# Padded row layout for the per-block message buffers in DRAM of a GNN scatter, sort and sum kernel

A Trainium2 kernel in raw Bass, reviewed for correctness before it was run.

## The reference

~~~python
import numpy as np
import jax
import jax.numpy as jnp
def _softmax(x, axis=-1):
    return jax.nn.softmax(x, axis=axis)
def _gelu(x):
    return jax.nn.gelu(x, approximate=True)
def _silu(x):
    return jax.nn.silu(x)
def _sigmoid(x):
    return jax.nn.sigmoid(x)
def _layernorm(x, axis=-1, eps=1e-05):
    m = jnp.mean(x, axis=axis, keepdims=True)
    v = jnp.var(x, axis=axis, keepdims=True)
    return (x - m) / jnp.sqrt(v + eps)
def _scatter_add(tgt, idx, src, axis=0):
    return tgt.at[idx].add(src)
def _segment_sum(src, seg, n):
    return jax.ops.segment_sum(src, seg, n)
kernel_name = 'mk_gnn_resnorm_d1_gnn_r8_1e75c5'
def setup_inputs(seed: int=0):
    np.random.seed(seed)
    _w = jnp.asarray
    def _rec_inputs():
        import jax
        import jax.numpy as jnp
        _gk = jax.random.key(seed)
        x = -0.000202 + 1 * jax.random.normal(jax.random.fold_in(_gk, 1), (6250, 128), jnp.float32)
        _s = jax.random.randint(jax.random.fold_in(_gk, 2), (50000,), 0, 6250, jnp.int32)
        _d = jax.random.randint(jax.random.fold_in(_gk, 3), (50000,), 0, 6250, jnp.int32)
        _loop = jnp.arange(6250, dtype=jnp.int32)
        src = jnp.concatenate([_s, _d, _loop])
        dst = jnp.concatenate([_d, _s, _loop])
        _o = jnp.argsort(dst, stable=True)
        src = src[_o]
        dst = dst[_o]
        edge_attr_128 = -4.21973e-05 + 0.999841 * jax.random.normal(jax.random.fold_in(_gk, 11), (106250, 128), jnp.float32)
        return (x, src, dst, edge_attr_128)
    x, src, dst, edge_attr_128 = _rec_inputs()
    def _L0_gnn_setup():
        import jax, jax.numpy as jnp
        import numpy as np
        N_NODES = 6250
        N_EDGES = 75000
        F = 128
        LOG2 = np.float32(np.log(2.0))
        def shifted_softplus(x):
            return jax.nn.softplus(x) - LOG2
        key = jax.random.key(seed)
        k1, k2, k3, k4, k5 = jax.random.split(key, 5)
        nodes = jax.random.normal(k1, (N_NODES, F), dtype=jnp.float32)
        edges = jax.random.normal(k2, (N_EDGES, F), dtype=jnp.float32)
        edge_index = jax.random.randint(k3, (2, N_EDGES), 0, N_NODES, dtype=jnp.int32)
        W1 = jax.random.normal(k4, (F, F), dtype=jnp.float32) * np.float32(1.0 / np.sqrt(F))
        W2 = jax.random.normal(k5, (F, F), dtype=jnp.float32) * np.float32(1.0 / np.sqrt(F))
        b1 = jnp.zeros((F,), dtype=jnp.float32)
        b2 = jnp.zeros((F,), dtype=jnp.float32)
        return {'nodes': nodes, 'edges': edges, 'edge_index': edge_index, 'W1': W1, 'b1': b1, 'W2': W2, 'b2': b2}
    _L0_gnn_all = _L0_gnn_setup()
    _L0_gnn_in = {k: v for k, v in _L0_gnn_all.items() if k in ('W1', 'b1', 'W2', 'b2')}
    del _L0_gnn_all
    return {'x': x, 'src': src, 'dst': dst, 'edge_attr_128': edge_attr_128, 'L0_gnn_W1': _L0_gnn_in['W1'], 'L0_gnn_b1': _L0_gnn_in['b1'], 'L0_gnn_W2': _L0_gnn_in['W2'], 'L0_gnn_b2': _L0_gnn_in['b2']}
def reference(x, src, dst, edge_attr_128, L0_gnn_W1, L0_gnn_b1, L0_gnn_W2, L0_gnn_b2):
    import jax
    import jax.numpy as jnp
    def _L0_gnn_ref(nodes, edges, edge_index, W1, b1, W2, b2):
        import jax, jax.numpy as jnp
        import numpy as np
        N_NODES = 6250
        N_EDGES = 75000
        F = 128
        LOG2 = np.float32(np.log(2.0))
        def shifted_softplus(x):
            return jax.nn.softplus(x) - LOG2
        x = shifted_softplus(edges @ W1 + b1)
        x = x @ W2 + b2
        receiver = edge_index[0]
        sender = edge_index[1]
        msg = nodes[sender] * x
        out = jax.ops.segment_sum(msg, receiver, num_segments=nodes.shape[0])
        return out
    edge_index = jnp.stack([src, dst])
    x = _layernorm(x + _L0_gnn_ref(x, edge_attr_128, edge_index, L0_gnn_W1, L0_gnn_b1, L0_gnn_W2, L0_gnn_b2), axis=-1)
    return x
_drawn_inputs = setup_inputs
def setup_inputs(seed=0):
    import zlib
    import numpy as np
    out = dict(_drawn_inputs(seed))
    spreads = {'L0_gnn_b1': (0.0, 0.1), 'L0_gnn_b2': (0.0, 0.1)}
    factors = {}
    for name, (base, spread) in spreads.items():
        noise = np.random.default_rng([zlib.crc32(name.encode()), seed]).standard_normal(out[name].shape)
        drawn = base * np.exp(spread * noise) if base else spread * noise
        out[name] = jnp.asarray(drawn.astype(out[name].dtype))
    for name, factor in factors.items():
        out[name] = (out[name] * factor).astype(out[name].dtype)
    return out
~~~

## The kernel before

This version passed the check below.

Parts that the change does not touch are left out, as marked.

~~~python
import math
from contextlib import ExitStack
from itertools import groupby
import numpy as np
import concourse.bass as bass
from concourse import mybir
P = 128
TILES = 4
GROUP = P * TILES
DEPTH = 4
ROUND = 4
COLS = ROUND * TILES
LN2 = math.log(2.0)
EPS = 1e-5
SPLITS = 3
BLOCKS = 49
KINDS = BLOCKS + 1
WIDTH = P + 4
CHUNKS = (52, 52, 52, 36, 16)
SIGMAS = 5.5
DRIFT = 60
FILL_ROWS = 12
ENGINES = 16
BUFFERS = 2
ITEM_TILES = 6
ITEM_BLOCKS = 4
REGIONS = 4
HOTS = 4
def gnn_program(nc, x, src, dst, edge, w1, b1, w2, b2, out):
    fp32, bf16 = mybir.dt.float32, mybir.dt.bfloat16
    i32, u16, u8 = mybir.dt.int32, mybir.dt.uint16, mybir.dt.uint8
    ALU, ACT, AX = mybir.AluOpType, mybir.ActivationFunctionType, mybir.AxisListType
    nodes, feat = x.shape
    edges = edge.shape[0]
    assert feat == P and -(-nodes // P) == BLOCKS
    groups = -(-edges // GROUP)
    whole = edges // GROUP
    assert groups == whole + 1 and sum(CHUNKS) == groups
    last_start = edges - GROUP
    repeated = whole * GROUP - last_start
    max_base = nodes - P
    late_groups = groups - P
    tail = nodes - P * (BLOCKS - 1)
    rounds = groups // ROUND
    chunk_n = len(CHUNKS)
    max_cols = max(CHUNKS) * TILES
    max_rounds = max(CHUNKS) // ROUND
    def first_group(c):
        return sum(CHUNKS[:c])
    def chunk_of(g):
        return next(c for c in range(chunk_n) if g < first_group(c + 1))
    def loops(c, b, margin):
        n0, n1 = (first_group(h) * GROUP * nodes / edges for h in (c, c + 1))
        low = max(b * P, n0 - margin if c else 0)
        return max(0, min((b + 1) * P, nodes, n1 + margin) - low)
    def share(c, b):
        n = CHUNKS[c] * GROUP - (repeated if c == chunk_n - 1 else 0)
        return n * (edges - nodes) / edges * min(P, nodes - b * P) / nodes
    def tiles_of(c, b):
        if b == BLOCKS:
            return 2 if c == chunk_n - 1 else 0
        mean = share(c, 0)
        most = mean + SIGMAS * math.sqrt(mean) + loops(c, min(b, BLOCKS - 2), DRIFT)
        return math.ceil(most / P)
    def cap(c, b):
        return P * tiles_of(c, b)
    def least(c, b):
        mean = share(c, b)
        low = max(0, mean - SIGMAS * math.sqrt(mean) + loops(c, b, -DRIFT))
        return cap(c, b) - math.ceil((cap(c, b) - low) / FILL_ROWS) * FILL_ROWS
    def extra(c):
        n = [tiles_of(c, b) for b in range(BLOCKS)]
        more = [b for b in range(BLOCKS) if n[b] > min(n)]
        assert max(n) == min(n) + 1 and more == list(range(more[0], more[0] + len(more)))
        return min(n), more[0], len(more)
    def rows_of(c):
        return sum(cap(c, b) for b in range(KINDS))
    buffer_rows = max(rows_of(c) for c in range(chunk_n))
    def chunk_row(c):
        return c % BUFFERS * buffer_rows
    def block_row(c, b):
        return chunk_row(c) + sum(cap(c, a) for a in range(b))
    sorted_rows = BUFFERS * buffer_rows + max(CHUNKS) * GROUP
    items = []
    for c in range(chunk_n):
        for k, same in groupby(range(BLOCKS), lambda b: tiles_of(c, b)):
            same = list(same)
            n = min(ITEM_TILES // k, ITEM_BLOCKS)
            items += [(c, b, min(n, same[-1] + 1 - b), k) for b in same[::n]]
    first_item = [next(i for i, item in enumerate(items) if item[0] == c) for c in range(chunk_n)]
    first_item.append(len(items))
    ctx = ExitStack()
    with ctx:
        def sb(name, shape, dtype):
            return ctx.enter_context(nc.sbuf_tensor(name, shape, dtype))
        def bank(name):
            return ctx.enter_context(nc.psum_tensor(name, [P, GROUP], fp32))
        def sem(name):
            return ctx.enter_context(nc.semaphore(name))
        def sems(name, n):
            return [sem(f"{name}{k}") for k in range(n)]
        messages = nc.dram_tensor("messages", (sorted_rows, WIDTH), fp32, kind="Internal").ap()
        dst_ids = nc.dram_tensor("dst_ids", (groups, GROUP), u8, kind="Internal").ap()
        dst_full = nc.dram_tensor("dst_full", (groups, GROUP), u16, kind="Internal").ap()
        src_ids = nc.dram_tensor("src_ids", (groups, GROUP), u16, kind="Internal").ap()
        spare = -(-(BLOCKS * P + 1 + P - nodes) // FILL_ROWS)
        table_rows = nodes + spare * FILL_ROWS
        table = nc.dram_tensor("table", (table_rows, feat), fp32, kind="Internal").ap()
        ident = sb("ident", [P, P], fp32)
        lower = sb("lower", [P, P], fp32)
        strict = sb("strict", [P, P], bf16)
        ones = sb("ones", [P, P], bf16)
        ones_f = sb("ones_f", [P, P], fp32)
        one = sb("one", [P, 1], fp32)
        eps = sb("eps", [P, 1], fp32)
        lane = sb("lane", [P, 1], fp32)
        lane_row = sb("lane_row", [P, chunk_n * P], fp32)
        kind_row = sb("kind_row", [P, KINDS], bf16)
        zeros = sb("zeros", [P, FILL_ROWS * WIDTH], fp32)
        w1_sb = sb("w1_sb", [P, P], fp32)
        w2_sb = sb("w2_sb", [P, P], fp32)
        b1_col = sb("b1_col", [P, 1], fp32)
        b1_neg = sb("b1_neg", [P, 1], fp32)
        b1_rows = sb("b1_rows", [P, P], fp32)
        b2_bc = sb("b2_bc", [P, P], fp32)
        b2_part = sb("b2_part", [P, SPLITS, P], bf16)
        b2_rest = sb("b2_rest", [P, SPLITS, P], fp32)
        b2_sum = sb("b2_sum", [P, 2, P], bf16)
        b2_rows = sb("b2_rows", [P, TILES, P], bf16)
        id_n = (P, late_groups)
        id_in = [sb(f"id_in{k}", [n, 2, GROUP], i32) for k, n in enumerate(id_n)]
        id_out = [sb(f"id_out{k}", [n, GROUP], u8) for k, n in enumerate(id_n)]
        src_f = [sb(f"src_f{k}", [n, GROUP], fp32) for k, n in enumerate(id_n)]
        repeated_ids = sb("repeated_ids", [1, repeated], i32)
        lo = sb("lo", [P, 2], fp32)
        hi = sb("hi", [P, 2], fp32)
        base_f = sb("base_f", [P, 2], fp32)
        base_diag = sb("base_diag", [P, groups], fp32)
        span = sb("span", [P, 2], fp32)
        outside = sb("outside", [P, 2], fp32)
        outside_any = sb("outside_any", [P, 1], fp32)
        base_row = sb("base_row", [1, groups], i32)
        over = sb("over", [1, chunk_n, 2 * BLOCKS], fp32)
        most_row = sb("most_row", [1, chunk_n, BLOCKS], fp32)
        least_row = sb("least_row", [1, BUFFERS, BLOCKS], fp32)
        over_any = sb("over_any", [1, 1], fp32)
        flag = sb("flag", [1, 1], i32)
        node_i = sb("node_i", [P, groups * TILES], i32)
        block_of = sb("block_of", [P, groups * TILES], bf16)
        lane_of = sb("lane_of", [P, groups * TILES], fp32)
        kind_hot = sb("kind_hot", [P, 2, max_cols * KINDS], bf16)
        by8 = sb("by8", [P, max_rounds, 8, KINDS], bf16)
        counts = sb("counts", [P, 2, max_rounds, KINDS], bf16)
        counts_so_far = sb("counts_so_far", [P, 2, max_rounds, KINDS], bf16)
        equal = sb("equal", [P, 2, max_rounds, COLS], bf16)
        earlier = sb("earlier", [P, max_rounds, COLS], bf16)
        offset = sb("offset", [P, 2, max_cols], fp32)
        chosen = sb("chosen", [P, COLS, KINDS], fp32)
        rank_sum = sb("rank_sum", [P, 2, COLS], fp32)
        row_idx = sb("row_idx", [P, groups * TILES], i32)
# ... lines 161 to 245 left out
        rstd_ready = sem("rstd_ready")
        shift_ready = sem("shift_ready")
        norm_ready = sem("norm_ready")
        out_saved = sem("out_saved")
        flag_ready = sem("flag_ready")
        g_arrived = sem("g_arrived")
        g_table_set = sem("g_table_set")
        g_ids_ready = sem("g_ids_ready")
        g_ids_saved = sem("g_ids_saved")
        g_edge_in = sem("g_edge_in")
        g_rows_in = sem("g_rows_in")
        g_cols_in = sem("g_cols_in")
        g_idx_ready = sem("g_idx_ready")
        g_gathered = sem("g_gathered")
        g_gathers_started = sem("g_gathers_started")
        g_adds_started = sem("g_adds_started")
        g_transposed = sem("g_transposed")
        g_edge_t = sem("g_edge_t")
        g_h = sem("g_h")
        g_abs = sem("g_abs")
        g_exp = sem("g_exp")
        g_log = sem("g_log")
        g_soft = sem("g_soft")
        g_w = sem("g_w")
        g_msg = sem("g_msg")
        g_src_col = sem("g_src_col")
        g_same = sem("g_same")
        g_to_trash = sem("g_to_trash")
        g_add_idx = sem("g_add_idx")
        g_comb = sem("g_comb")
        g_summed = sem("g_summed")
        g_added = sem("g_added")
        g_y_in = sem("g_y_in")
        g_stats = sem("g_stats")
        g_mean_var = sem("g_mean_var")
        g_std = sem("g_std")
        g_rstd = sem("g_rstd")
        g_shift = sem("g_shift")
        g_norm = sem("g_norm")
        g_out_saved = sem("g_out_saved")
        block = ctx.enter_context(nc.Block())
        steps = groups + 4
        loop_items = first_item[chunk_n - 1]
        item_step = []
        for c in range(chunk_n - 1):
            n = first_item[c + 1] - first_item[c]
            begin = first_group(c + 1) + 8
            stretch = CHUNKS[c + 1] - (9 if c < chunk_n - 2 else 2)
            item_step += [begin + i * stretch // n for i in range(n)]
        items_at = {s: [i for i in range(loop_items) if item_step[i] == s]
                    for s in range(steps + 8)}
        assert all(sum(items[i][2] for i in mine) <= ITEM_BLOCKS and len(mine) <= min(HOTS, REGIONS)
                   for mine in items_at.values())
        last_step = max(steps, max(item_step) + 2)
        last_n = items[-1][2]
        out_stores = len(items) - loop_items + (last_n > 1)
        def slot(g):
            return g % DEPTH, g // DEPTH
        def scattered_by(g):
            return [16 * TILES * ((g - b) // DEPTH + 1) for b in range(DEPTH)]
        def columns(c):
            return slice(first_group(c) * TILES, first_group(c + 1) * TILES)
        def hot_view(c):
            n = CHUNKS[c] * TILES
            return kind_hot[:, c % 2, 0:KINDS * n].rearrange("p (n b) -> p n b", b=KINDS)
        def out_views(b0, n):
            return out[b0 * P:(b0 + n) * P, :].rearrange("(b l) f -> l b f", l=P)
        def fills(c, rows_at_once):
            found = []
            for (low, high), same in groupby(range(BLOCKS), lambda b: (least(c, b), cap(c, b))):
                same = list(same)
                for b in same[::ENGINES]:
                    n = min(ENGINES, same[-1] + 1 - b)
                    place = messages[block_row(c, b):block_row(c, b + n), :].rearrange(
                        "(b r) w -> b r w", b=n)
                    step = rows_at_once if n > 1 else high - low
                    for r0 in range(low, high, step):
                        r1 = min(high, r0 + step)
                        found.append((
                            place[:, r0:r1, :].rearrange("b (m r) w -> b m (r w)", r=FILL_ROWS),
                            zeros[0:n, :].unsqueeze(1).broadcast_to(
                                [n, (r1 - r0) // FILL_ROWS, FILL_ROWS * WIDTH])))
            r0, r1 = chunk_row(c) + rows_of(c), chunk_row(c) + buffer_rows
            if r1 > r0:
                r = (r1 - r0) // 32
                assert r <= FILL_ROWS
                found.append((messages[r0:r1, :].rearrange("(p r) w -> p (r w)", p=32),
                              zeros[0:32, 0:r * WIDTH]))
            return found
        fills_of = [fills(c, FILL_ROWS * (4 if c else 100)) for c in range(BUFFERS)]
        def lane_parts(k):
            j0, j1 = k * P * TILES, (k * P + id_n[k]) * TILES
            both = [(c, slice(max(j0, columns(c).start), min(j1, columns(c).stop))) for c in range(chunk_n)]
            return [(c, part) for c, part in both if part.start < part.stop]
        def region_view(i):
            c, b, n, k = items[i]
            return messages[block_row(c, b):block_row(c, b + n), :].rearrange(
                "(b p k) w -> p b (k w)", b=n, p=P)
        def region_tile(i):
            c, b, n, k = items[i]
            return region[:, i % REGIONS, 0:n * k, :].rearrange("p (b k) w -> p b (k w)", b=n)
        def last_bank(i):
            return (ps_y, ps_t, ps_h[0], ps_h[1])[(i - loop_items) % 4]
        def counted_at(c):
            return first_group(c) // ROUND + 2
        def ranks_until(r):
            return r + sum(counted_at(c) < r for c in range(chunk_n))
        PIECES = 8
        piece_at = {}
        for c in range(chunk_n - 1):
            every = max(1, (CHUNKS[c] - 12) // PIECES)
            for j in range(PIECES):
                piece_at[first_group(c) + 4 + j * every] = (c + 1, j)
        @block.sync
        def _(sp):
            ids = (dst, src)
            def load_ids(k, j, arrived):
                if k == 0:
                    sp.dma_start(id_in[0][:, j, :], ids[j][0:P * GROUP].rearrange("(p e) -> p e", p=P)
                                 ).then_inc(arrived, 16)
                    return
                for p0, n in ((0, 64), (64, late_groups - 65)):
                    e0 = (P + p0) * GROUP
                    sp.dma_start(id_in[1][p0:p0 + n, j, :],
                                 ids[j][e0:e0 + n * GROUP].rearrange("(p e) -> p e", p=n)
                                 ).then_inc(arrived, 16)
                last = id_in[1][late_groups - 1:late_groups, j, :]
                if j == 0:
                    sp.dma_start(last, dst[last_start:edges].rearrange("(p e) -> p e", p=1)
                                 ).then_inc(arrived, 16)
                else:
                    sp.wait_ge(repeated_set, 1)
                    sp.dma_start(last[:, 0:repeated], repeated_ids[:, :]).then_inc(arrived, 16)
                    sp.dma_start(last[:, repeated:GROUP],
                                 src[last_start + repeated:edges].rearrange("(p e) -> p e", p=1)
                                 ).then_inc(arrived, 16)
            def save_ids(k):
                sp.wait_ge(ids_ready, k + 1)
                sp.dma_start(dst_ids[k * P:k * P + id_n[k], :], id_out[k][:, :]).then_inc(ids_saved, 16)
            def load_edges(g):
                b, rnd = slot(g)
                if g >= DEPTH:
                    sp.wait_ge(transposed, g - DEPTH + 1)
                start = last_start if g == whole else g * GROUP
                sp.dma_start(edge_sb[:, b, :, :].rearrange("p q f -> p (q f)"),
                             edge[start:start + GROUP, :].rearrange("(p q) f -> p (q f)", q=TILES)
                             ).then_inc(edge_in[b], 16)
            def load_rows(g):
                b, rnd = slot(g)
                if g >= DEPTH:
                    sp.wait_ge(onehot_ready, g - DEPTH + 1)
                if g in (0, P):
                    sp.wait_ge(ids_saved, 16 * (g // P + 1))
                sp.dma_start(id_rows[:, b, :],
                             dst_ids[g:g + 1, :].broadcast_to([P, GROUP])).then_inc(rows_in[b], 16)
            def load_window(g):
                b, rnd = slot(g)
                if g in (0, P):
                    sp.wait_ge(base_ready, g // P + 1)
                base = sp.value_load(base_row[0:1, g:g + 1], min_val=0, max_val=max_base)
                if g >= DEPTH:
                    sp.wait_ge(x_summed, g - DEPTH + 1)
                sp.dma_start(window_x[:, b, :], x[bass.ds(base, P), :]).then_inc(window_in[b], 16)
            def load_region(i):
                c = items[i][0]
# ... lines 411 to 436 left out
            for s in range(last_step):
# ... lines 438 to 452 left out
                if s >= 4 and todo:
                    c, place, zero = todo.pop(0)
                    sp.dma_start(place, zero).then_inc(prefilled[c], 16)
            assert not todo
            for i in range(loop_items, len(items)):
# ... lines 458 to 505 left out
        def _(pool):
            pool.memset(repeated_ids[:, :], BLOCKS * P).then_inc(repeated_set, 1)
            pool.memset(zeros[:, :], 0.0).then_inc(zeros_set, 1)
            pool.wait_ge(zeros_set, 1)
            for place, zero in fills_of[0]:
                pool.dma_start(place, zero).then_inc(prefilled[0], 16)
            pool.memset(ident[:, :], 0.0).then_inc(pool_const, 1)
            pool.memset(lower[:, :], 1.0).then_inc(pool_const, 1)
            pool.memset(strict[:, :], 1.0).then_inc(pool_const, 1)
            pool.iota(lane[:, :], pattern=[[0, 1]], base=0, channel_multiplier=1,
                      allow_small_or_imprecise_dtypes=True).then_inc(pool_const, 1)
            pool.iota(kind_row[:, :], pattern=[[1, KINDS]], base=0, channel_multiplier=0,
                      allow_small_or_imprecise_dtypes=True).then_inc(pool_const, 1)
            pool.iota(lane_row[:, :], pattern=[[1, chunk_n * P]], base=0, channel_multiplier=0,
# ... lines 520 to 529 left out
            for g in range(groups):
# ... lines 531 to 542 left out
                for q in range(TILES):
                    j = g * TILES + q
                    pool.indirect_dma_start(
                        out=messages,
                        out_offset=bass.IndirectOffsetOnAxis(ap=row_idx[:, j:j + 1], axis=0),
                        in_=msg[:, b, q, :], in_offset=None).then_inc(scattered[b], 16)
# ... lines 549 to 675 left out
        def _(dve):
# ... lines 677 to 690 left out
            dve.wait_ge(dve_const, 9)
            for row, of, n_chunks in ((most_row, cap, chunk_n), (least_row, least, BUFFERS)):
                for c in range(n_chunks):
                    for n, same in groupby(range(BLOCKS), lambda b: of(c, b)):
                        same = list(same)
                        done[0] += 1
                        nc.vector.memset(row[:, c, same[0]:same[-1] + 1], float(n)).then_inc(prep, 1)
            def find_base(k):
                n, g0 = id_n[k], k * P
                dve.wait_ge(dst_in[k], (16, 48)[k])
                then(nc.vector.tensor_reduce(lo[0:n, k:k + 1], id_in[k][:, 0, :], AX.X, ALU.min))
                then(nc.vector.tensor_reduce(hi[0:n, k:k + 1], id_in[k][:, 0, :], AX.X, ALU.max))
                then(nc.vector.tensor_scalar(base_f[:, k:k + 1], lo[:, k:k + 1], float(max_base), None,
                                             ALU.min))
                if k == 0:
# ... lines 706 to 710 left out
                dve.wait_ge(base_sum, k + 1)
                into = (ps_x, ps_y)[k]
                nc.vector.tensor_copy(base_row[:, g0:g0 + n], into[0:1, 0:n]).then_inc(base_ready, 1)
            def find_outside():
                then(nc.vector.tensor_tensor(span[:, :], hi[:, :], base_f[:, :], ALU.subtract))
                then(nc.vector.tensor_scalar(outside[:, :], span[:, :], float(P - 1), None, ALU.is_gt))
                nc.vector.tensor_reduce(outside_any[:, :], outside[:, :], AX.X, ALU.max
                                        ).then_inc(outside_ready, 1)
            def turn_src(k):
                n = id_n[k]
                cols = slice(k * P * TILES, (k * P + n) * TILES)
                dve.wait_ge(src_turned, k + 1)
                turned = (ps_w[0], ps_y)[k][:, :].rearrange("p (q g) -> p g q", q=TILES)[:, 0:n, :]
                then(nc.vector.tensor_copy(
                    node_i[:, cols].rearrange("p (g q) -> p g q", q=TILES), turned))
                then(nc.vector.tensor_scalar(row_idx[:, cols], node_i[:, cols], 7, None,
                                             ALU.arith_shift_right))
                then(nc.vector.tensor_copy(block_of[:, cols], row_idx[:, cols]))
                then(nc.vector.tensor_scalar(node_i[:, cols], node_i[:, cols], P - 1, None,
                                             ALU.bitwise_and))
                for c, part in lane_parts(k):
                    nc.vector.tensor_scalar(lane_of[:, part], node_i[:, part], float(c * P), None, ALU.add
                                            ).then_inc(lanes_ready, 1)
            def prepare(c, j):
                n = CHUNKS[c] * TILES
                r = n // COLS
                hots, kinds = hot_view(c), block_of[:, columns(c)]
                if j < 4:
                    j0, j1 = j * n // 4, (j + 1) * n // 4
                    nc.vector.tensor_tensor(
                        hots[:, j0:j1, :], kinds[:, j0:j1].unsqueeze(2).broadcast_to([P, j1 - j0, KINDS]),
                        kind_row[:, :].unsqueeze(1).broadcast_to([P, j1 - j0, KINDS]), ALU.is_equal
                    ).then_inc(prep, 1)
                    done[0] += 1
                elif j == 4:
                    dve.wait_ge(prep, done[0])
                    rows = hots.rearrange("p (r c) b -> p r c b", c=COLS)
                    part = by8[:, 0:r, :, :]
                    then(nc.vector.tensor_tensor(part, rows[:, :, 0:8, :], rows[:, :, 8:16, :], ALU.add))
                    then(nc.vector.tensor_tensor(part[:, :, 0:4, :], part[:, :, 0:4, :],
                                                 part[:, :, 4:8, :], ALU.add))
                    then(nc.vector.tensor_tensor(part[:, :, 0:2, :], part[:, :, 0:2, :],
                                                 part[:, :, 2:4, :], ALU.add))
                    then(nc.vector.tensor_tensor(counts[:, c % 2, 0:r, :], part[:, :, 0, :],
                                                 part[:, :, 1, :], ALU.add))
                elif j == 5:
                    then(nc.vector.memset(counts_so_far[:, c % 2, 0, :], 0.0))
                    for k in range(1, r):
                        then(nc.vector.tensor_tensor(
                            counts_so_far[:, c % 2, k, :], counts_so_far[:, c % 2, k - 1, :],
                            counts[:, c % 2, k - 1, :], ALU.add))
                else:
                    by_round = kinds.rearrange("p (r c) -> p r c", c=COLS)
                    if j == 6:
                        then(nc.vector.memset(earlier[:, 0:r, :], 0.0))
                    for d in (range(1, 8) if j == 6 else range(8, COLS)):
                        same = equal[:, d % 2, 0:r, d:COLS]
                        then(nc.vector.tensor_tensor(same, by_round[:, :, d:COLS],
                                                     by_round[:, :, 0:COLS - d], ALU.is_equal))
                        then(nc.vector.tensor_tensor(earlier[:, 0:r, d:COLS], earlier[:, 0:r, d:COLS],
                                                     same, ALU.add))
                    if j == 7:
                        k, b0, m = extra(c)
                        into = offset[:, c % 2, 0:n]
                        then(nc.vector.tensor_scalar(into, kinds, float(b0), 0.0, ALU.subtract, ALU.max))
                        then(nc.vector.tensor_scalar(into, into, float(m), float(P), ALU.min, ALU.mult))
                        then(nc.vector.tensor_tensor(into, into, earlier[:, 0:r, :].rearrange(
                            "p r c -> p (r c)"), ALU.add))
                        nc.vector.scalar_tensor_tensor(into, kinds, float(P * k), into,
                                                       ALU.mult, ALU.add).then_inc(chunk_ready, 1)
                        dve.wait_ge(chunk_ready, c + 1)
            def choose(r):
                c = chunk_of(r * ROUND)
                k = r - first_group(c) // ROUND
                dve.wait_ge(rank_ready, ranks_until(r) + 1)
                hots = hot_view(c)[:, k * COLS:(k + 1) * COLS, :]
                nc.vector.tensor_tensor(
                    chosen[:, :, :], ps_r[:, 0:KINDS].unsqueeze(1).broadcast_to([P, COLS, KINDS]),
                    hots, ALU.mult).then_inc(rank_taken, 1)
            def sum_chosen(r):
                c = chunk_of(r * ROUND)
                dve.wait_ge(rank_taken, ranks_until(r) + 1)
                nc.vector.tensor_reduce(rank_sum[:, r % 2, :], chosen[:, :, :], AX.X, ALU.add
                                        ).then_inc(rank_summed, 1)
            def place(r):
                c = chunk_of(r * ROUND)
                k = r - first_group(c) // ROUND
                dve.wait_ge(rank_summed, r + 1)
                nc.vector.scalar_tensor_tensor(
                    row_idx[:, r * COLS:(r + 1) * COLS], rank_sum[:, r % 2, :], float(chunk_row(c)),
                    offset[:, c % 2, k * COLS:(k + 1) * COLS], ALU.add, ALU.add
                ).then_inc(row_idx_ready, 1)
            def check_counts(c):
                dve.wait_ge(rank_ready, ranks_until(counted_at(c)) + 2)
                total = ps_r[0:1, 0:BLOCKS]
                if c < BUFFERS:
                    then(nc.vector.tensor_tensor(over[:, c, BLOCKS:2 * BLOCKS], total,
                                                 least_row[:, c, :], ALU.is_lt))
                nc.vector.tensor_tensor(over[:, c, 0:BLOCKS], total, most_row[:, c, :], ALU.is_gt
                                        ).then_inc(rank_taken, 1)
            find_base(0)
            turn_src(0)
            def make_bias():
                dve.wait_ge(weights_in, 64)
                then(nc.vector.tensor_scalar(b1_neg[:, :], b1_col[:, :], -1.0, None, ALU.mult))
                nc.vector.tensor_scalar(b1_rows[:, :], ones_f[:, :], b1_col[:, 0:1], -LN2,
                                        ALU.mult, ALU.add).then_inc(b1_ready, 1)
                dve.wait_ge(b2_shift, 1)
                then(nc.vector.tensor_tensor(b2_bc[:, :], ps_w[1][:, 0:P], b2_bc[:, :], ALU.add))
                rest = b2_bc[:, :]
                for k in range(SPLITS):
                    then(nc.vector.tensor_copy(b2_part[:, k, :], rest))
                    then(nc.vector.tensor_tensor(b2_rest[:, k, :], rest, b2_part[:, k, :], ALU.subtract))
                    rest = b2_rest[:, k, :]
                then(nc.vector.tensor_scalar(b2_sum[:, 0, :], b2_part[:, 0, :], ident[:, 0:1], None,
                                             ALU.mult))
                then(nc.vector.scalar_tensor_tensor(b2_sum[:, 1, :], b2_part[:, 1, :], ident[:, 1:2],
                                                    b2_sum[:, 0, :], ALU.mult, ALU.add))
                for q in range(TILES):
                    nc.vector.scalar_tensor_tensor(b2_rows[:, q, :], b2_part[:, 2, :],
                                                   ident[:, 2:3], b2_sum[:, 1, :],
                                                   ALU.mult, ALU.add).then_inc(b2_ready, 1)
            def make_onehot(g):
                b, rnd = slot(g)
                dve.wait_ge(rows_in[b], 16 * (rnd + 1))
                if g >= 2:
                    dve.wait_ge(x_summed, g - 1)
                nc.vector.tensor_scalar(onehot[:, g % 2, :], id_rows[:, b, :], lane[:, 0:1],
                                        None, ALU.is_equal).then_inc(onehot_ready, 1)
            def softplus(g):
                dve.wait_ge(log_ready, g + 1)
                if g >= 2:
                    dve.wait_ge(w_ready, g - 1)
                nc.vector.scalar_tensor_tensor(soft[:, g % 2, :], ps_h[g % 2][:, :], b1_neg[:, 0:1],
                                               softlog[:, g % 2, :], ALU.max, ALU.add
                                               ).then_inc(soft_ready, 1)
# ... lines 847 to 866 left out
            def add_y(mine, sums):
                c, b = items[mine[0]][0:2]
                n = sum(items[i][2] for i in mine)
                if mine[0] == 0:
                    dve.wait_ge(x_in, 32)
# ... lines 872 to 881 left out
            sum_chosen(0)
            place(0)
            for s in range(last_step):
                g = s - 3
# ... lines 886 to 896 left out
                if s < groups and s % ROUND == 3 and r < rounds:
                    place(r)
                if s < groups and s % ROUND == 3 and r == counted_at(chunk_of(s)):
                    check_counts(chunk_of(s))
# ... lines 901 to 969 left out
            def general_path():
                nc.vector.drain().then_inc(g_arrived, 1)
                dve.wait_ge(g_arrived, 5)
                then(nc.vector.tensor_scalar(trash_col[:, :], lane[:, :], float(BLOCKS * P + 1), None,
                                             ALU.add))
                general(0)
# ... lines 976 to 994 left out
        def _(pe):
            def sum_base(k):
                n, g0 = id_n[k], k * P
                pe.wait_ge(diag_ready, k + 1)
                into = (ps_x, ps_y)[k]
                nc.tensor.matmul(into[:, 0:n], ones_f[0:n, :], base_diag[0:n, g0:g0 + n],
                                 start=True, stop=True).then_inc(base_sum, 1)
            def turn_src(k):
                n = id_n[k]
                into = (ps_w[0], ps_y)[k]
                pe.wait_ge(src_ready, k + 1)
                if k == 1:
                    pe.wait_ge(base_ready, 2)
                for q in range(TILES):
                    last = nc.tensor.transpose(into[:, q * P:q * P + n], src_f[k][:, q::TILES],
                                               ident[0:n, 0:n])
                last.then_inc(src_turned, 1)
# ... lines 1012 to 1050 left out
            def rank(r):
# ... lines 1052 to 1055 left out
                if r:
                    pe.wait_ge(rank_taken, ranks_until(r))
                nc.tensor.matmul(ps_r[:, 0:KINDS], strict[:, :], counts[:, c % 2, k, :],
                                 start=True, stop=False)
                nc.tensor.matmul(ps_r[:, 0:KINDS], ones[:, :], counts_so_far[:, c % 2, k, :],
                                 start=False, stop=True).then_inc(rank_ready, 1)
            def count_chunk(c):
                k = CHUNKS[c] // ROUND - 1
                pe.wait_ge(rank_taken, ranks_until(counted_at(c)) + 1)
                nc.tensor.matmul(ps_r[:, 0:KINDS], ones[:, :], counts[:, c % 2, k, :],
                                 start=True, stop=False)
                nc.tensor.matmul(ps_r[:, 0:KINDS], ones[:, :], counts_so_far[:, c % 2, k, :],
                                 start=False, stop=True).then_inc(rank_ready, 1)
            def sum_block(i, into):
                _, _, n, tiles = items[i]
                pe.wait_ge(hot_ready, i + 1)
                for a in range(n):
                    for k in range(tiles):
                        last = nc.tensor.matmul(into[:, a * feat:(a + 1) * feat],
                                                hot[:, i % HOTS, a * tiles + k, :],
                                                region[:, i % REGIONS, a * tiles + k, 0:feat],
# ... lines 1077 to 1159 left out
_INPUTS = ["x", "src", "dst", "edge_attr_128", "L0_gnn_W1", "L0_gnn_b1", "L0_gnn_W2", "L0_gnn_b2"]
def kernel(**inputs):
# ... lines 1162 to 1165 left out
    for name in _INPUTS:
        a = np.ascontiguousarray(inputs[name])
        arrays[f"in_{name}"] = a
        views.append(nc.dram_tensor(f"in_{name}", a.shape, mybir.dt.from_np(a.dtype),
                                    kind="ExternalInput").ap())
    shape = np.asarray(inputs["x"]).shape
    views.append(nc.dram_tensor("out", shape, mybir.dt.float32, kind="ExternalOutput").ap())
    gnn_program(nc, *views)
    return run_bass_kernel_spmd(nc, [arrays], core_ids=[0]).results[0]["out"]
~~~

## The change

The kernel sorts edge messages into a DRAM buffer by receiver block, one fixed-capacity region per block and chunk, and later loads each region and sums it with one-hot matmuls. This version puts `GAP = 2` spare rows after every block region, so that neighbouring regions no longer abut. `rows_of`, `block_row` and the on-chip row-index formula all use the padded pitch. A new helper, `places`, gives the zero fills and the region loads a view of the `cap(c, b)` usable rows of each block.

~~~diff
--- before.py
+++ after.py
@@ -19,8 +19,9 @@
 CHUNKS = (52, 52, 52, 36, 16)
 SIGMAS = 5.5
 DRIFT = 60
 FILL_ROWS = 12
+GAP = 2
 ENGINES = 16
 BUFFERS = 2
 ITEM_TILES = 6
 ITEM_BLOCKS = 4
@@ -73,14 +74,14 @@
         more = [b for b in range(BLOCKS) if n[b] > min(n)]
         assert max(n) == min(n) + 1 and more == list(range(more[0], more[0] + len(more)))
         return min(n), more[0], len(more)
     def rows_of(c):
-        return sum(cap(c, b) for b in range(KINDS))
+        return sum(cap(c, b) + GAP for b in range(KINDS))
     buffer_rows = max(rows_of(c) for c in range(chunk_n))
     def chunk_row(c):
         return c % BUFFERS * buffer_rows
     def block_row(c, b):
-        return chunk_row(c) + sum(cap(c, a) for a in range(b))
+        return chunk_row(c) + sum(cap(c, a) + GAP for a in range(b))
     sorted_rows = BUFFERS * buffer_rows + max(CHUNKS) * GROUP
     items = []
     for c in range(chunk_n):
         for k, same in groupby(range(BLOCKS), lambda b: tiles_of(c, b)):
@@ -309,16 +310,18 @@
             n = CHUNKS[c] * TILES
             return kind_hot[:, c % 2, 0:KINDS * n].rearrange("p (n b) -> p n b", b=KINDS)
         def out_views(b0, n):
             return out[b0 * P:(b0 + n) * P, :].rearrange("(b l) f -> l b f", l=P)
+        def places(c, b, n):
+            return messages[block_row(c, b):block_row(c, b + n), :].rearrange(
+                "(b r) w -> b r w", b=n)[:, 0:cap(c, b), :]
         def fills(c, rows_at_once):
             found = []
             for (low, high), same in groupby(range(BLOCKS), lambda b: (least(c, b), cap(c, b))):
                 same = list(same)
                 for b in same[::ENGINES]:
                     n = min(ENGINES, same[-1] + 1 - b)
-                    place = messages[block_row(c, b):block_row(c, b + n), :].rearrange(
-                        "(b r) w -> b r w", b=n)
+                    place = places(c, b, n)
                     step = rows_at_once if n > 1 else high - low
                     for r0 in range(low, high, step):
                         r1 = min(high, r0 + step)
                         found.append((
@@ -338,10 +341,9 @@
             both = [(c, slice(max(j0, columns(c).start), min(j1, columns(c).stop))) for c in range(chunk_n)]
             return [(c, part) for c, part in both if part.start < part.stop]
         def region_view(i):
             c, b, n, k = items[i]
-            return messages[block_row(c, b):block_row(c, b + n), :].rearrange(
-                "(b p k) w -> p b (k w)", b=n, p=P)
+            return places(c, b, n).rearrange("b (p k) w -> p b (k w)", p=P)
         def region_tile(i):
             c, b, n, k = items[i]
             return region[:, i % REGIONS, 0:n * k, :].rearrange("p (b k) w -> p b (k w)", b=n)
         def last_bank(i):
@@ -775,9 +777,9 @@
                         then(nc.vector.tensor_scalar(into, kinds, float(b0), 0.0, ALU.subtract, ALU.max))
                         then(nc.vector.tensor_scalar(into, into, float(m), float(P), ALU.min, ALU.mult))
                         then(nc.vector.tensor_tensor(into, into, earlier[:, 0:r, :].rearrange(
                             "p r c -> p (r c)"), ALU.add))
-                        nc.vector.scalar_tensor_tensor(into, kinds, float(P * k), into,
+                        nc.vector.scalar_tensor_tensor(into, kinds, float(P * k + GAP), into,
                                                        ALU.mult, ALU.add).then_inc(chunk_ready, 1)
                         dve.wait_ge(chunk_ready, c + 1)
             def choose(r):
                 c = chunk_of(r * ROUND)
~~~

## The check

The check is the build for the chip, then a run in the instruction-level simulator with its race detector on. The run must end, and the outputs must be finite and agree with the reference within bounds. The ways it can end:

A. it passes
B. a data race: two accesses to the same memory (SBUF, PSUM or DRAM) that nothing orders, a PSUM bank conflict among them
C. a semaphore race: a wait that different increments can meet, or an increment or clear that is not ordered with a wait and can change what the wait sees
D. deadlock or hang: instructions wait on each other for ever, whether the build finds the cycle, the simulator stops, or the run times out
E. NaN or inf turns up in an output or on the way
F. wrong values: finite, but they differ from the reference by more than the check allows
G. a read of memory that was never written or still holds another tile's data, or an access out of bounds
H. the build refuses the kernel: no space, an operand or instruction that the hardware rules do not allow, or a check of the builder such as low-precision accumulation
I. the chip stops the program with an error

## The review, before the run

**Row index against layout.** `block_row` now sums `cap(c, a) + GAP`. The Vector engine computes `kinds * (P * k + GAP)`, plus `P` for each extra-tile block before this one, plus `earlier`. For kind b both give b·(128k+2) + 128·(extra blocks before b), kind 49 in the last chunk included. All values are small integers in fp32, so they are exact. Safe.

**Views.** Every group passed to `places` has one capacity: items are grouped by `tiles_of`, fills by `(least, cap)`. The row count n·(cap+2) therefore divides by n. After the slice `[:, 0:cap(c, b), :]` the splits `(p k)` and `(m r)` and the merges `(k w)` and `(r w)` are still regular strides. Safe.

**Bounds and tail fill.** Every chunk gains the same 2·50 = 100 rows, so `r1 - r0` is unchanged. Chunk 0 has 33124 rows and chunks 1 and 2 have 33252. The tail is 128 rows, r = 4, and the assert holds. `sorted_rows` grows with `buffer_rows`. Safe.

**Semaphores.** The number of fills, items and scatters is unchanged, and no wait changes in the diff. The `prefilled` counts stay as they were. A chunk's layout already differed from that of the next chunk in its buffer, so ordering cannot have relied on matching rows. SBUF, PSUM and operand shapes are untouched.

**Initialisation of `messages`.** This place deserves the least trust. Only chunks 0 and 1 are prefilled (`fills_of = [... for c in range(BUFFERS)]`). Chunks 2, 3 and 4 reuse the buffers and read all `cap` rows of each block, though their scatters fill only part. Before the change this was sound: scatters covered the rows below `least`, fills covered `least` to `cap`, and the tail fill covered the rest. Every row of a buffer had been written once. Stale rows are harmless because `lane_of` carries `c * P`, so their one-hot is zero, but they must be finite.

The new gap rows are outside that cover. `fills` uses `places`, which stops at `cap`, and no scatter index reaches them. They would be harmless if later chunks had gaps at the same rows, and they do not.

- For a 52-group chunk the mean is about 513 per block. Adding 5.5σ gives about 638, so 5 tiles, or 6 where self-loops add more than about 2.
- Chunk 0 has 6 tiles in blocks 0–12: pitch 770.
- Chunk 2 has 6 tiles in blocks 24–37. Its blocks 0–23 have 5 tiles: pitch 642.
- Chunk 0, block 4 starts at 3080. Its gap is rows 3848 and 3849.
- Chunk 2, block 5 starts at 5·642 = 3210. Those rows are its offsets 638 and 639, inside its 640-row capacity.
- Chunk 2 scatters about 513 ± 23 rows there, so they are not overwritten.

The same happens at chunk 0 block 9: row 7698 is offset 636 of chunk 2 block 11. The extra blocks of chunks 1 and 3 move too.

`region_view` for that chunk 2 item therefore loads two never-written DRAM rows, which the simulator holds as NaN. The lane column is NaN, so `is_equal` gives 0. The matmul of `hot[...]` with `region[..., 0:feat]` then forms 0·NaN = NaN. It reaches all 128 nodes of block 5, then `y`, the normalisation and `out`. Reusing the buffer does not repair this, and no visible line clears the gaps.

The root is a read of unwritten memory, but a raw DRAM read returns the fill value, so the symptom should be a NaN. A zero fill of the gaps (or fills extended to `cap + GAP`) for chunks 0 and 1 would restore the old guarantee.

Chances: A 4%, B 2%, C 1%, D 1%, E 77%, F 3%, G 10%, H 1%, I 1%.

Forecast: E

## The result

The version produced NaN or inf.

~~~text
NonfiniteError: messages has 264 nan elements, 0.3125%
~~~

## The repair

A later version passed the same check. Against the failing version:

~~~diff
--- before.py
+++ after.py
@@ -62,26 +62,27 @@
             return 2 if c == chunk_n - 1 else 0
         mean = share(c, 0)
         most = mean + SIGMAS * math.sqrt(mean) + loops(c, min(b, BLOCKS - 2), DRIFT)
         return math.ceil(most / P)
     def cap(c, b):
         return P * tiles_of(c, b)
     def least(c, b):
         mean = share(c, b)
         low = max(0, mean - SIGMAS * math.sqrt(mean) + loops(c, b, -DRIFT))
-        return cap(c, b) - math.ceil((cap(c, b) - low) / FILL_ROWS) * FILL_ROWS
+        high = cap(c, b) + GAP
+        return high - math.ceil((high - low) / FILL_ROWS) * FILL_ROWS
     def extra(c):
         n = [tiles_of(c, b) for b in range(BLOCKS)]
         more = [b for b in range(BLOCKS) if n[b] > min(n)]
         assert max(n) == min(n) + 1 and more == list(range(more[0], more[0] + len(more)))
         return min(n), more[0], len(more)
     def rows_of(c):
-        return sum(cap(c, b) + GAP for b in range(KINDS))
+        return sum(cap(c, b) + GAP * (b < BLOCKS) for b in range(KINDS))
     buffer_rows = max(rows_of(c) for c in range(chunk_n))
     def chunk_row(c):
         return c % BUFFERS * buffer_rows
     def block_row(c, b):
         return chunk_row(c) + sum(cap(c, a) + GAP for a in range(b))
     sorted_rows = BUFFERS * buffer_rows + max(CHUNKS) * GROUP
     items = []
     for c in range(chunk_n):
         for k, same in groupby(range(BLOCKS), lambda b: tiles_of(c, b)):
@@ -307,22 +308,22 @@
         def columns(c):
             return slice(first_group(c) * TILES, first_group(c + 1) * TILES)
         def hot_view(c):
             n = CHUNKS[c] * TILES
             return kind_hot[:, c % 2, 0:KINDS * n].rearrange("p (n b) -> p n b", b=KINDS)
         def out_views(b0, n):
             return out[b0 * P:(b0 + n) * P, :].rearrange("(b l) f -> l b f", l=P)
         def places(c, b, n):
             return messages[block_row(c, b):block_row(c, b + n), :].rearrange(
-                "(b r) w -> b r w", b=n)[:, 0:cap(c, b), :]
+                "(b r) w -> b r w", b=n)
         def fills(c, rows_at_once):
             found = []
-            for (low, high), same in groupby(range(BLOCKS), lambda b: (least(c, b), cap(c, b))):
+            for (low, high), same in groupby(range(BLOCKS), lambda b: (least(c, b), cap(c, b) + GAP)):
                 same = list(same)
                 for b in same[::ENGINES]:
                     n = min(ENGINES, same[-1] + 1 - b)
                     place = places(c, b, n)
                     step = rows_at_once if n > 1 else high - low
                     for r0 in range(low, high, step):
                         r1 = min(high, r0 + step)
                         found.append((
                             place[:, r0:r1, :].rearrange("b (m r) w -> b m (r w)", r=FILL_ROWS),
@@ -336,19 +337,19 @@
                               zeros[0:32, 0:r * WIDTH]))
             return found
         fills_of = [fills(c, FILL_ROWS * (4 if c else 100)) for c in range(BUFFERS)]
         def lane_parts(k):
             j0, j1 = k * P * TILES, (k * P + id_n[k]) * TILES
             both = [(c, slice(max(j0, columns(c).start), min(j1, columns(c).stop))) for c in range(chunk_n)]
             return [(c, part) for c, part in both if part.start < part.stop]
         def region_view(i):
             c, b, n, k = items[i]
-            return places(c, b, n).rearrange("b (p k) w -> p b (k w)", p=P)
+            return places(c, b, n)[:, 0:cap(c, b), :].rearrange("b (p k) w -> p b (k w)", p=P)
         def region_tile(i):
             c, b, n, k = items[i]
             return region[:, i % REGIONS, 0:n * k, :].rearrange("p (b k) w -> p b (k w)", b=n)
         def last_bank(i):
             return (ps_y, ps_t, ps_h[0], ps_h[1])[(i - loop_items) % 4]
         def counted_at(c):
             return first_group(c) // ROUND + 2
         def ranks_until(r):
             return r + sum(counted_at(c) < r for c in range(chunk_n))
~~~

## Which parts matter

Each of these was run through the same check:

- only the part of the repair at lines 71 to 71 (from `return cap(c, b) - math.ceil((cap(c, b) - low) / FILL_ROWS) * FILL_ROW`) of the failing version: was refused by the build ("ValueError: Cannot solve for m in group ["m", "r"]. input_dims = [["b"], ["m", "r"], ["w"]], input_shape = [11, 262, 132], assignments = {"r": 12} /   line 1176, in kernel: gnn_program(nc, *views) /   line 339, in gnn_program: fills_of = [fills(c, FILL_ROWS * (4 if c else 100)) for c in range(BUFFERS)]")
- only the part of the repair at lines 316 to 319 (from `"(b r) w -> b r w", b=n)[:, 0:cap(c, b), :]`) of the failing version: was refused by the build ("ValueError: Cannot solve for m in group ["m", "r"]. input_dims = [["b"], ["m", "r"], ["w"]], input_shape = [11, 254, 132], assignments = {"r": 12} /   line 1175, in kernel: gnn_program(nc, *views) /   line 338, in gnn_program: fills_of = [fills(c, FILL_ROWS * (4 if c else 100)) for c in range(BUFFERS)]")
- the repair without its part at lines 71 to 71 (from `return cap(c, b) - math.ceil((cap(c, b) - low) / FILL_ROWS) * FILL_ROW`) of the failing version: was refused by the build ("ValueError: Cannot solve for m in group ["m", "r"]. input_dims = [["b"], ["m", "r"], ["w"]], input_shape = [11, 254, 132], assignments = {"r": 12} /   line 1175, in kernel: gnn_program(nc, *views) /   line 338, in gnn_program: fills_of = [fills(c, FILL_ROWS * (4 if c else 100)) for c in range(BUFFERS)]")
- the repair without its part at lines 316 to 319 (from `"(b r) w -> b r w", b=n)[:, 0:cap(c, b), :]`) of the failing version: was refused by the build ("ValueError: Cannot solve for m in group ["m", "r"]. input_dims = [["b"], ["m", "r"], ["w"]], input_shape = [11, 262, 132], assignments = {"r": 12} /   line 1176, in kernel: gnn_program(nc, *views) /   line 339, in gnn_program: fills_of = [fills(c, FILL_ROWS * (4 if c else 100)) for c in range(BUFFERS)]")
- the repair without its part at lines 345 to 345 (from `return places(c, b, n).rearrange("b (p k) w -> p b (k w)", p=P)`) of the failing version: was refused by the build ("ValueError: Cannot solve for k in group ["p", "k"]. input_dims = [["b"], ["p", "k"], ["w"]], input_shape = [1, 770, 132], assignments = {"p": 128} /   line 362, in gnn_program: @block.sync /   line 444, in _: load_region(i)")
- only the part of the repair at lines 78 to 78 (from `return sum(cap(c, b) + GAP for b in range(KINDS))`) of the failing version: produced NaN or inf, as before

## Why

**The fault.** `block_row` puts two spare rows after each block, but for the blocks `fills` writes zeros only inside `places(c, b, n)`, which the change cut with `[:, 0:cap(c, b), :]`. As long as no block exceeds its capacity, no computed scatter index lands in the spare rows either. In chunks 0 and 1 they are therefore never written.

That would be harmless if every later chunk had its spare rows in the same place. `fills_of` is built only for `range(BUFFERS)`, so chunk 2 reuses chunk 0's buffer without new fills, and its pitches differ. Blocks 0–12 of chunk 0 have 6 tiles, pitch 770. Blocks 0–23 of chunk 2 have 5 tiles, pitch 642. The usable rows of chunk 2 thus run over the spare rows of chunk 0.

Chunk 0's spare rows start at 770·b + 768. In chunk 2 the first five fall as follows:

- blocks 1, 2 and 3: offsets 126, 254 and 382, overwritten by the roughly 513 messages of the block;
- block 4: offsets 510 and 511, near the mean count, so perhaps overwritten;
- block 5: offsets 638 and 639, practically never overwritten.

**The message.** Two rows of `WIDTH` 132 are 264 elements. 264 is 0.3125% of 84480, and 84480 = 640 · 132. That is one 5-tile block, and `min(ITEM_TILES // k, ITEM_BLOCKS)` gives one block per item for k = 5. So a read through `region_view` tripped on the unwritten rows, before the matmul that sums that block. Arithmetic points to block 4 or block 5 of chunk 2. Which of them it was depends on a random count and is not settled.

**The repair.** The zero fills now run to `cap(c, b) + GAP`. Three parts belong together, and the runs show it:

- Extending the fills alone (lines 316–319) is refused: 770 − 516 = 254 rows do not divide by 12.
- Moving `least` alone (line 71) is refused: 768 − 506 = 262.
- With both, 770 − 506 = 264 = 22 · 12.
- Without line 345, `region_view` gets 770 rows, which do not split by 128. It must cut to `cap` itself, since `places` no longer does.

The new `least` still never exceeds `low`, though in some blocks it is two rows higher than before (386 against 384 in block 12 of chunk 0). The rows below it are still covered by scatters, and those from it to the end of the gap by fills.

**Line 78.** Alone it left the NaN. The repair without it is not run, but the arithmetic says it is needed. Kind 49 has capacity 0 in chunk 0, so its spare rows are 33122 and 33123. They come after block 48's gap and before the tail fill, which starts at `rows_of` = 33124. Chunk 2's block 48 starts at 32608, so they are its offsets 514 and 515. That block has 106 nodes and a mean near 425, so scatters would seldom reach them. Dropping the gap after kind 49 starts the tail fill at 33122.

The repair is a cure: every row a later chunk can read has been written once, and the check itself is unchanged. The row-index formula `P * k + GAP` has no part in the fault, and the repair leaves it alone.

## On a chip

Possibly: the unwritten rows would hold whatever DRAM contained, and nothing shown says what that is. Finite leftovers whose lane value matches no receiver would be harmless by the review's one-hot argument, while a NaN or an inf among the 128 message values, or a matching lane value, could spoil the sums of a block. This rests on the code; the lines that build the one-hot are left out.

## The review in hindsight

The review was right in cause and letter. The deciding step was asking whether the old guarantee, "Every row of a buffer had been written once", survived, and then laying chunk 0's gaps over chunk 2's blocks: "rows 3848 and 3849" as "offsets 638 and 639". The tool's 264 elements in 640 rows match that case.

There are two real flaws. Choosing block 4 of chunk 0, the surer case, is not one of them, though it skipped block 3, whose gap, rows 3078 and 3079, falls at offsets 510 and 511 of chunk 2's block 4; that block may have been the first to fail.

One of its two remedies was too short. It offered "fills extended to `cap + GAP`", but the run of that part is refused, because 254 rows do not divide by `FILL_ROWS`. The other, "A zero fill of the gaps", was not run.

On the tail fill it wrote "`r1 - r0` is unchanged" and "Safe". The size is indeed unchanged, but the start was not checked. `rows_of` counted a gap after kind 49, so the tail fill began two rows past block 48's gap. The `KINDS` range in `rows_of` against the `BLOCKS` range in `fills` shows this without a run.

It followed the NaN through the matmul to `out`; the tool stopped earlier, at the read of `messages`.

## What to carry to other kernels

When padding is put into a buffer that later passes reuse with another layout, check that the initial fill covers the padding too, by laying one layout's gaps over the next one's usable rows with numbers. Check the padding after the last and after empty regions as well, and where each tail fill starts. If fills go in fixed pieces, check that the length from the new start to the new end is a whole number of pieces: the runs that moved only one of them were refused by the build.
